# A change to a kernel

A Trainium2 kernel in Tile for eight cores. Each change is traced through the code before it is run; then its result is given, and at the end why.

## The inputs

From the reference program:

~~~python
kernel_name = 'mk_flamingo_gated_d2_seqx_r4_b24d50'
~~~

The reference program's inputs, by name, type and shape, before any split over the cores:

~~~text
x: bfloat16 [8, 112, 1024]
ctx_4096: bfloat16 [8, 375, 1024]
g_xattn: bfloat16 [2]
g_ffn: bfloat16 [2]
L0_xattn_Wq: bfloat16 [1024, 4096]
L0_xattn_Wk: bfloat16 [1024, 1024]
L0_xattn_Wv: bfloat16 [1024, 1024]
L0_xattn_Wo: bfloat16 [4096, 1024]
L0_xattn_q_norm_w: bfloat16 [128]
L0_xattn_k_norm_w: bfloat16 [128]
L0_ffn_weight: bfloat16 [1024, 1024]
L1_xattn_Wq: bfloat16 [1536, 1024]
L1_xattn_Wk: bfloat16 [384, 1024]
L1_xattn_Wv: bfloat16 [384, 1024]
L1_xattn_Wo: bfloat16 [1024, 1536]
L1_ffn_A: bfloat16 [8, 16, 1024]
L1_ffn_B: bfloat16 [8, 1024, 16]
L1_ffn_Wr: bfloat16 [8, 1024]
L1_ffn_br: bfloat16 [8]
~~~

## The kernel

This version passes the check below.

~~~python
import concourse.bass as bass
from concourse import mybir
from concourse.kernels.custom_comms.operand import get_peer_info
from concourse.libnrt import ArmIdentity
from concourse.masks import make_identity
AF = mybir.ActivationFunctionType
ALU = mybir.AluOpType
AX = mybir.AxisListType
BF = mybir.dt.bfloat16
F32 = mybir.dt.float32
L0 = 16
X0 = 128
NQ = 112
NC_ = 375
NKV = NQ + NC_
D = 1024
G0 = 8
HD1 = 96
def input_shard_spec():
    b = ("core_a", "core_b", "hbm")
    return {"x": (b, None, None), "ctx_4096": (b, None, None)}
def _bcast_rows(ap, parts, n, offset=0):
    return bass.AP(tensor=ap.tensor, offset=ap.offset + offset, ap=[[0, parts], [1, n]])
def kernel(tc, ins, outs):
    nc = tc.nc
    x = ins["x"][0]
    ctx = ins["ctx_4096"][0]
    out = outs[0]
    v, s, t, gp, sp = nc.vector, nc.scalar, nc.tensor, nc.gpsimd, nc.sync
    with tc.sbuf_pool(name="const", bufs=1) as cp, \
         tc.sbuf_pool(name="w", bufs=1) as wp, \
         tc.sbuf_pool(name="act", bufs=1) as ap_, \
         tc.sbuf_pool(name="ring", bufs=2) as rp, \
         tc.psum_pool(name="ps", bufs=1) as pp:
        def psum(tag, bufs, shape=(128, 512), dt=F32, name=None):
            return pp.tile(list(shape), dt, tag=tag, bufs=bufs, name=name or tag)
        sched = tc.manual_schedule(engines={mybir.EngineType.PE, mybir.EngineType.DVE, mybir.EngineType.SP, mybir.EngineType.Pool, mybir.EngineType.Activation})
        sched.__enter__()
        sync_dep = mybir.DependencyInfo(mybir.DependencyClass.Sync, mybir.DependencyReason.DATA)
        wq_hist = []
        def wload(out_, in_, lag=3):
            d = gp.dma_start(out=out_, in_=in_)
            if len(wq_hist) >= lag:
                tc.add_manual_dep(d.ins, wq_hist[-lag].ins.name, sync_dep, reason="bound the queued weight traffic")
            if not wq_hist:
                tc.add_manual_dep(d.ins, x_load.ins.name, sync_dep, reason="the context goes first")
            wq_hist.append(d)
        RB = 12
        def wtile(shape, name, dt=BF):
            return wp.tile(shape, dt, tag="w0", bufs=RB, name=name)
        xT = ap_.tile([128, 8, NQ], BF, name="xT")
        hT = ap_.tile([128, 8, 512], BF, name="hT")
        xin = ap_.tile([128, 4, D], BF, tag="kvB", name="xin")
        crows = [128, 128, NC_ - 256]
        sp.dma_start(out=xin[:, 0:2, :], in_=ctx[0:256, :].rearrange("(j p) d -> p j d", p=128))
        x_load = sp.dma_start(out=xin[0:NQ, 3, :], in_=x[:, :])
        ident = cp.tile([128, 128], BF, name="ident")
        make_identity(nc, ident[:])
        g4 = cp.tile([128, 4], BF, name="g4")
        s.dma_start(out=g4[:, 0:2], in_=_bcast_rows(ins["g_xattn"][:], 128, 2))
        s.dma_start(out=g4[:, 2:4], in_=_bcast_rows(ins["g_ffn"][:], 128, 2))
        qkw = cp.tile([128, 2], BF, name="qkw")
        brb = cp.tile([NQ, 8], BF, name="brb")
        wr = cp.tile([8, D], BF, name="wr")
        wk_src = ins["L0_xattn_Wk"].rearrange("(k p) n -> p k n", p=128)
        wk0 = []
        for c in range(2):
            w_ = wtile([128, 8, 512], "wk0")
            for e in range(2):
                if (c, e) == (0, 0):
                    sp.dma_start(out=w_[:, :, 0:256], in_=wk_src[:, :, 0:256])
                    sp.dma_start(out=xin[0:crows[2], 2, :], in_=ctx[256:NC_, :])
                else:
                    wload(w_[:, :, 256 * e:256 * e + 256], wk_src[:, :, 512 * c + 256 * e:512 * c + 256 * e + 256], lag=8)
            wk0.append(w_)
            if c == 0:
                gp.dma_start(out=qkw[:, 0:1], in_=ins["L0_xattn_q_norm_w"][:].rearrange("(p o) -> p o", o=1))
                gp.dma_start(out=qkw[:, 1:2], in_=ins["L0_xattn_k_norm_w"][:].rearrange("(p o) -> p o", o=1))
        wq_src = ins["L0_xattn_Wq"].rearrange("(k p) n -> p k n", p=128)
        wo_src = ins["L0_xattn_Wo"].rearrange("(c p) n -> p c n", p=128)
        wqs, wos = {}, {}
        def load_wq(g):
            wq = wqs[g] = wtile([128, 8, 512], "wq")
            for e in range(2):
                wload(wq[:, :, 256 * e:256 * e + 256], wq_src[:, :, 512 * g + 256 * e:512 * g + 256 * e + 256])
        def load_wo(g):
            wo = wos[g] = wtile([128, 4, D], "wo")
            for e in range(2):
                wload(wo[:, 2 * e:2 * e + 2, :], wo_src[:, 4 * g + 2 * e:4 * g + 2 * e + 2, :])
        load_wq(0)
        wv0 = []
        wv_src = ins["L0_xattn_Wv"].rearrange("(k p) n -> p k n", p=128)
        for c in range(2):
            w_ = wtile([128, 8, 512], "wv0")
            for e in range(2):
                wload(w_[:, :, 256 * e:256 * e + 256], wv_src[:, :, 512 * c + 256 * e:512 * c + 256 * e + 256])
            wv0.append(w_)
            if c == 0:
                load_wq(1)
                load_wo(0)
        ones_mean = cp.tile([128, 128], BF, name="ones_mean")
        v.memset(ones_mean[:], 1.0 / D)
        ones = cp.tile([128, 128], BF, name="ones")
        v.memset(ones[:], 1.0)
        eps = cp.tile([128, 3], F32, name="eps")
        v.memset(eps[:, 0:1], 1e-5)
        v.memset(eps[:, 1:2], 1e-6)
        v.memset(eps[:, 2:3], 128.0 * 1e-6)
        tg = cp.tile([128, 4], F32, name="tg")
        s.activation(out=tg[:], in_=g4[:], func=AF.Tanh)
        s.preload_act_table_set("natural_log_exp_and_others")
        tg16 = cp.tile([128, 1], F32, name="tg16")
        wqk = cp.tile([128, 1], F32, name="wqk")
        P = [cp.tile([NQ, 4, 512], BF, name=f"P{i}") for i in range(3)]
        for p_ in P:
            v.memset(p_[:, :, 0:L0], 0.0)
            v.memset(p_[:, :, L0 + NKV:512], 0.0)
        v.memset(hT[:, :, 0:L0], 0.0)
        h1 = ap_.tile([128, 8, 128], BF, name="h1")
        v.memset(h1[:, :, 0:L0], 0.0)
        class LayerNorm:
            def mean(self, src, tag, xc=None, sq=None):
                mp = psum(tag, 1, name="mp")
                for k in range(8):
                    t.matmul(mp[:, 0:NQ], ones_mean[:], src[:, k, :], start=k == 0, stop=k == 7)
                self.xc = xc if xc is not None else rp.tile([128, 8, NQ], BF, tag="xc", bufs=1, name="xc")[:]
                for i in (0, 4):
                    v.tensor_tensor(out=self.xc[:, i:i + 4, :], in0=src[:, i:i + 4, :], in1=mp[:, 0:NQ].unsqueeze(1).broadcast_to([128, 4, NQ]), op=ALU.subtract)
                self.sq = sq if sq is not None else rp.tile([128, 8, NQ], BF, tag="sq", bufs=1, name="sq")[:]
                for i in (0, 4):
                    s.activation(out=self.sq[:, i:i + 4, :], in_=self.xc[:, i:i + 4, :], func=AF.Square)
            def var(self, tag):
                vp = psum(tag, 1, name="vp")
                for k in range(8):
                    t.matmul(vp[:, 0:NQ], ones_mean[:], self.sq[:, k, :], start=k == 0, stop=k == 7)
                lnv = rp.tile([128, NQ], F32, tag="lnv", bufs=1, name="lnv")
                s.activation(out=lnv[:], in_=vp[:, 0:NQ], func=AF.Ln, bias=eps[:, 0:1])
                self.rstd = rp.tile([128, NQ], F32, tag="rstd", bufs=1, name="rstd")
                s.activation(out=self.rstd[:], in_=lnv[:], func=AF.Exp, scale=-0.5)
            def normed(self, dst):
                v.tensor_tensor(out=dst, in0=self.xc, in1=self.rstd[:].unsqueeze(1).broadcast_to([128, 8, NQ]), op=ALU.mult)
        filler = []
        def fill(ns):
            while filler and ns > 0:
                cost, fn = filler.pop(0)
                fn()
                ns -= cost
        KT = ap_.tile([128, 8, 512], BF, tag="kvA", name="KT")
        V0 = ap_.tile([128, 4, D], BF, tag="kvB", name="V0")
        kps, ksqs = {}, {}
        def k_ctx(h, lo=0, hi=NC_):
            if lo == 0:
                kps[h] = psum("sc", 3, name="kp") if h % 5 < 3 else psum("o", 2, name="kp")
            for k in range(8):
                t.matmul(kps[h][:, NQ + lo:NQ + hi], wk0[h // 4][:, k, 128 * (h % 4):128 * (h % 4) + 128], hT[:, k, X0 + lo:X0 + hi], start=k == 0, stop=k == 7)
        def k_lat(h):
            kp = kps[h]
            for k in range(8):
                t.matmul(kp[:, 0:NQ], wk0[h // 4][:, k, 128 * (h % 4):128 * (h % 4) + 128], hT[:, k, L0:X0], start=k == 0, stop=k == 7)
            ksq = ksqs[h] = rp.tile([128, NKV], BF, tag="ksq", name="ksq")
            s.activation(out=ksq[:], in_=kp[:, 0:NKV], func=AF.Square)
        def k_norm(h):
            kp = kps[h]
            ss = psum(("q", "av")[h % 2], 1, name="ss")
            t.matmul(ss[:, 0:NKV], ones[:], ksqs[h][:], start=True, stop=True)
            rk = rp.tile([128, NKV], F32, tag="rk", name="rk")
            s.activation(out=rk[:], in_=ss[:, 0:NKV], func=AF.Ln, scale=1.0 / 128.0, bias=eps[:, 1:2])
            s.activation(out=rk[:], in_=rk[:], func=AF.Exp, scale=-0.5)
            v.scalar_tensor_tensor(out=KT[:, h, 0:NKV], in0=kp[:, 0:NKV], scalar=wqk[:], in1=rk[:], op0=ALU.mult, op1=ALU.mult)
        def queue_proj(cost, mm, evac, tag="fl", bufs=1):
            box = []
            def step(k):
                if k == 0:
                    box.append(psum(tag, bufs, name="flp"))
                mm(box[0], k)
                if k == 7:
                    evac(box[0])
            for k in range(8):
                filler.append((cost, lambda k=k: step(k)))
        tok = lambda j: slice(128 * j, min(128 * j + 128, L0 + NKV))
        rows_of = lambda j: min(128, L0 + NKV - 128 * j)
        def q_v0(j, c, tag, bufs):
            rows = rows_of(j)
            def mm(p_, k):
                t.matmul(p_[0:rows, :], hT[:, k, tok(j)], wv0[c][:, k, :], start=k == 0, stop=k == 7)
            def evac(p_):
                if c == 0 and j < 2:
                    v.tensor_copy(out=V0[0:rows, j, 0:512], in_=p_[0:rows, :])
                else:
                    s.copy(out=V0[0:rows, j, 512 * c:512 * c + 512], in_=p_[0:rows, :])
            queue_proj(263, mm, evac, tag, bufs)
        QTs, rqs, PTs = {}, {}, {}
        last_turn = [None]
        qps, qsqs, smx, ATs = {}, {}, {}, {}
        def q_proj(g, half):
            wq = wqs[g]
            if half == 0:
                qps[g] = psum("q", 1, name="qp")
            qp = qps[g]
            for h in (2 * half, 2 * half + 1):
                for k in range(8):
                    t.matmul(qp[:, NQ * h:NQ * h + NQ], wq[:, k, 128 * h:128 * h + 128], hT[:, k, L0:X0], start=k == 0, stop=k == 7)
            if half == 1:
                qsq = qsqs[g] = rp.tile([128, 4 * NQ], BF, tag="qsq", name="qsq")
                s.activation(out=qsq[:], in_=qp[:, 0:4 * NQ], func=AF.Square)
                QT = QTs[g] = rp.tile([128, 4 * NQ], BF, tag="QT", name="QT")
                v.tensor_copy(out=QT[:], in_=qp[:, 0:4 * NQ])
        def q_norm(g):
            qsq = qsqs[g]
            qn = psum("av", 1, name="qn")
            for h in range(4):
                t.matmul(qn[0:NQ, h:h + 1], qsq[:, NQ * h:NQ * h + NQ], ones[:, 0:1], start=True, stop=True)
            lnq = rp.tile([NQ, 4], F32, tag="lnq", name="lnq")
            s.activation(out=lnq[:], in_=qn[0:NQ, 0:4], func=AF.Ln, bias=eps[0:NQ, 2:3])
            rq = rqs[g] = rp.tile([NQ, 4], F32, tag="rq", name="rq")
            s.activation(out=rq[:], in_=lnq[:], func=AF.Exp, scale=-0.5)
        def sm_tiles(key):
            smx[key] = [rp.tile([NQ, 4], F32, tag=n, name=n) for n in ("mx", "nb", "sm", "ri")]
        keys = slice(L0, L0 + NKV)
        def score0(g, h):
            if h == 0:
                sm_tiles(g)
            mx, nb, sm, ri = smx[g]
            Pt, sca = P[g % 3], rqs[g][:, h:h + 1]
            sc = psum("sc", 3, name="sc")
            t.matmul(sc[0:NQ, 0:NKV], QTs[g][:, NQ * h:NQ * h + NQ], KT[:, g, 0:NKV], start=True, stop=True)
            v.tensor_reduce(out=mx[:, h:h + 1], in_=sc[0:NQ, 0:NKV], op=ALU.max, axis=AX.X)
            v.tensor_scalar(out=nb[:, h:h + 1], in0=mx[:, h:h + 1], scalar1=sca, scalar2=-1.0, op0=ALU.mult, op1=ALU.mult)
            s.activation(out=Pt[:, h, keys], in_=sc[0:NQ, 0:NKV], func=AF.Exp, bias=nb[:, h:h + 1], scale=sca, accum_out=sm[:, h:h + 1])
        def norm0(g, h):
            _, _, sm, ri = smx[g]
            Pt = P[g % 3]
            v.reciprocal(out=ri[:, h:h + 1], in_=sm[:, h:h + 1])
            v.tensor_scalar(out=Pt[:, h, keys], in0=Pt[:, h, keys], scalar1=ri[:, h:h + 1], scalar2=None, op0=ALU.mult)
            n = 2 if g >= G0 - 2 else 4
            if h % n == n - 1:
                if h < 4 - n or n == 4:
                    PTs[g] = rp.tile([128, 16, NQ], BF, tag="PT", bufs=2, name="PT")
                last_turn[0] = sp.dma_start_transpose(out=PTs[g][:, 4 * (h + 1 - n):4 * (h + 1), :], in_=Pt[:, h + 1 - n:h + 1, :].rearrange("p h c -> p (h c)"))
                if (g, h) == (G0 - 2, 3):
                    last_wf()
        def attend(g):
            PTv = PTs[g][:].rearrange("p (h j) q -> p j h q", j=4)
            av = psum("av", 1, name="av")
            for j in range(4):
                rows = rows_of(j)
                t.matmul(av[:, 0:4 * NQ].rearrange("p (h q) -> p h q", h=4), V0[0:rows, j, 128 * g:128 * g + 128], PTv[0:rows, j], start=j == 0, stop=j == 3)
            AT = ATs[g] = rp.tile([128, 4 * NQ], BF, tag="AT", name="AT")
            s.copy(out=AT[:], in_=av[:, 0:4 * NQ])
        def o_mm(g, h, n):
            o_ = (oA, oB)[n // 4]
            t.matmul(o_[:, NQ * (n % 4):NQ * (n % 4) + NQ], wos[g][:, h, 128 * n:128 * n + 128], ATs[g][:, NQ * h:NQ * h + NQ],
                     start=(g == 0 and h == 0 and n % 4 == 0), stop=(g == G0 - 1 and h == 3), skip_group_check=True)
        def o_proj(g, half):
            for h in (2 * half, 2 * half + 1):
                for n in range(8):
                    o_mm(g, h, n)
        LAG = 2
        wa = wp.tile([128, 8, 144], BF, name="wa")
        wk1 = wp.tile([128, 8, 384], BF, name="wk1")
        wv1 = wp.tile([128, 8, 384], BF, name="wv1")
        load_wo(1)
        for w_, nm in ((wk1, "Wk"), (wv1, "Wv")):
            d = sp.dma_start_transpose(out=w_[:], in_=ins["L1_xattn_" + nm][:, :])
            tc.add_manual_dep(d.ins, wq_hist[-3].ins.name, sync_dep, reason="the first layer's weights go first")
        for g in range(2, G0):
            load_wq(g)
            load_wo(g)
        wf = []
        wf_src = ins["L0_ffn_weight"].rearrange("(k p) n -> p k n", p=128)
        for c in range(2):
            w_ = wtile([128, 8, 512], "wf")
            for e in range(2 - c):
                wload(w_[:, :, 256 * e:256 * e + 256], wf_src[:, :, 512 * c + 256 * e:512 * c + 256 * e + 256])
            wf.append(w_)
        def last_wf():
            wload(wf[1][:, :, 256:512], wf_src[:, :, 768:1024])
            tc.add_manual_dep(wq_hist[-1].ins, last_turn[0].ins.name, sync_dep, reason="behind the attention's transposes")
            gp.dma_start(out=brb[:], in_=_bcast_rows(ins["L1_ffn_br"][:], NQ, 8))
            gp.dma_start(out=wr[:], in_=ins["L1_ffn_Wr"][:, :])
        wq1 = []
        def load_q1():
            c = len(wq1)
            wq1.append(wtile([128, 8, 384], "wq1"))
            sp.dma_start_transpose(out=wq1[c][:], in_=ins["L1_xattn_Wq"][384 * c:384 * c + 384, :])
        KT1 = ap_.tile([HD1, 4, NKV], BF, name="KT1")
        V1 = ap_.tile([128, 4, 384], BF, name="V1")
        def q_k1(c, tag="fl", bufs=1):
            def mm(p_, k):
                t.matmul(p_[:, 0:NC_], wk1[:, k, 128 * c:128 * c + 128], hT[:, k, X0:L0 + NKV], start=k == 0, stop=k == 7)
            def evac(p_):
                i = 0
                while i < 4:
                    n = 4 * c + i
                    h, to = divmod(n, 3)
                    size = 1
                    while i + size < 4 and to + size < 3 and (i, to) in ((0, 0), (2, 0)) and size < (4, 2)[i // 2]:
                        size += 1
                    s.copy(out=KT1[32 * to:32 * to + 32 * size, h, NQ:NKV], in_=p_[32 * i:32 * i + 32 * size, 0:NC_])
                    i += size
            queue_proj(193, mm, evac, tag, bufs)
        def q_v1(j, tag="fl", bufs=1):
            rows = rows_of(j)
            def mm(p_, k):
                t.matmul(p_[0:rows, 0:384], hT[:, k, tok(j)], wv1[:, k, :], start=k == 0, stop=k == 7)
            def evac(p_):
                s.copy(out=V1[0:rows, j, :], in_=p_[0:rows, 0:384])
            queue_proj(198, mm, evac, tag, bufs)
        for j in range(4):
            q_v0(j, 0, *(("fl", 1) if j in (0, 3) else ("o", 2)))
        for j in range(4):
            q_v0(j, 1, *(("fl", 1) if j else ("o", 2)))
        def turn_in(j, rows, dst, tag):
            tp = psum(tag, 1, shape=(128, 8, 128), dt=BF, name="tin")
            for k in range(8):
                t.transpose(tp[:, k, 0:rows], xin[0:rows, j, 128 * k:128 * k + 128], ident[0:rows, 0:rows])
            v.tensor_copy(out=dst, in_=tp[:, :, 0:rows])
        ln0 = LayerNorm()
        place = lambda j: hT[:, :, X0 + 128 * j:X0 + 128 * j + crows[j]]
        turn_in(0, 128, place(0), "fl")
        turn_in(1, 128, place(1), "av")
        turn_in(3, NQ, xT[:], "fl")
        k_ctx(0, 0, 256)
        ln0.mean(xT, "q")
        turn_in(2, crows[2], place(2), "av")
        k_ctx(1, 0, 256)
        k_ctx(0, 256)
        k_ctx(1, 256)
        ln0.var("q")
        ln0.normed(hT[:, :, L0:X0])
        k_ctx(2)
        k_ctx(3)
        v.tensor_tensor(out=wqk[:], in0=qkw[:, 0:1], in1=qkw[:, 1:2], op=ALU.mult)
        v.tensor_scalar(out=tg16[:], in0=tg[:, 3:4], scalar1=16.0, scalar2=None, op0=ALU.mult)
        for h in range(8):
            k_lat(h)
            if h > 0:
                k_norm(h - 1)
            if 0 < h < 5:
                k_ctx(h + 3)
            if h > 4:
                fill(800)
        k_norm(7)
        q_proj(0, 0)
        q_proj(0, 1)
        fill(1050)
        q_norm(0)
        budget = {0: (1050, 1050, 1050), 1: (1050, 1050, 1050), 6: (772, 772, 0), 7: (0, 772, 0)}
        for g in range(G0):
            if g == 6:
                q_v1(1)
                q_v1(2)
                q_v1(3, "sc", 3)
                q_k1(0)
                q_k1(1, "sc", 3)
                q_k1(2, "sc", 3)
            score0(g, 0)
            if g == G0 - 1:
                fill(772)
                attend(g - LAG)
            score0(g, 1)
            norm0(g, 0)
            fill(budget.get(g, (1050, 1050, 0))[0])
            if g < G0 - 1:
                q_proj(g + 1, 0)
            if LAG <= g < G0 - 1:
                attend(g - LAG)
            score0(g, 2)
            norm0(g, 1)
            if g < G0 - 1:
                q_proj(g + 1, 1)
            fill(budget.get(g, (1050, 1050, 0))[1])
            score0(g, 3)
            norm0(g, 2)
            if g == LAG:
                oA = psum("o", 2, name="oA")
                oB = psum("o", 2, name="oB")
            if g >= LAG:
                o_proj(g - LAG, 0)
            fill(budget.get(g, (0, 0, 0))[2])
            if g < G0 - 1:
                q_norm(g + 1)
            norm0(g, 3)
            if g >= LAG:
                o_proj(g - LAG, 1)
        fill(4 * 198)
        attend(G0 - 2)
        fill(4 * 198)
        o_proj(G0 - 2, 0)
        o_proj(G0 - 2, 1)
        fill(6 * 193)
        attend(G0 - 1)
        fill(4 * 193)
        for p in range(2):
            for h in range(4):
                for n in range(4 * p, 4 * p + 4):
                    o_mm(G0 - 1, h, n)
        ws = rp.tile([128, 2, 8], F32, name="ws")
        wm = rp.tile([128, 8], BF, name="wm")
        junk = rp.tile([128, 8, NQ], BF, tag="sq", bufs=1, name="junk")
        def row_sums(eng, c, k):
            if eng is s:
                s.activation(out=junk[:].rearrange("p k q -> p (k q)")[:, 0:512], in_=wf[c][:, k, :], func=AF.Copy, accum_out=ws[:, c, k:k + 1])
            else:
                v.tensor_reduce(out=ws[:, c, k:k + 1], in_=wf[c][:, k, :], op=ALU.add, axis=AX.X)
        for k in range(10):
            row_sums(v, k // 8, k % 8)
        for k in range(2, 6):
            row_sums(s, 1, k)
        for _ in range(4):
            load_q1()
        wo1 = []
        for c in range(3):
            w_ = wtile([128, 4, D], "wo1")
            d_wo = sp.dma_start_transpose(out=w_[:], in_=ins["L1_xattn_Wo"][:, 512 * c:512 * c + 512])
            wo1.append(w_)
        sp.dma_start_transpose(out=wa[:, :, 0:128], in_=ins["L1_ffn_A"].rearrange("h r d -> (h r) d"))
        x1b = ap_.tile([128, 8, NQ], BF, name="x1b")
        x1f = ap_.tile([128, 8, NQ], F32, name="x1f")
        x2f = ap_.tile([128, 8, NQ], F32, name="x2f")
        halves = lambda a, b: [(p_[:, 0:4 * NQ].rearrange("p (n q) -> p n q", n=4), slice(4 * i, 4 * i + 4)) for i, p_ in enumerate((a, b))]
        for pv, sl in halves(oA, oB):
            v.scalar_tensor_tensor(out=x1b[:, sl, :], in0=pv, scalar=tg[:, 0:1], in1=xT[:, sl, :], op0=ALU.mult, op1=ALU.add)
        wrp = psum("av", 1, shape=(128, 8, 8), dt=BF, name="wrp")
        for k in range(8):
            t.transpose(wrp[:, k, :], wr[:, 128 * k:128 * k + 128], ident[0:8, 0:8])
        fill(400)
        l1 = LayerNorm()
        l1.mean(x1b, "q")
        v.tensor_copy(out=wa[:, :, 128:136], in_=wrp[:])
        for k in range(6, 8):
            row_sums(v, 1, k)
        v.tensor_tensor(out=ws[:, 0, :], in0=ws[:, 0, :], in1=ws[:, 1, :], op=ALU.add)
        v.tensor_scalar(out=wm[:], in0=ws[:, 0, :], scalar1=1.0 / D, scalar2=None, op0=ALU.mult)
        fill(570)
        wb = wp.tile([128, D], BF, name="wb")
        fA, fB, fC = [psum("sc", 3, name=n) for n in ("fA", "fB", "fC")]
        f_parts = [(fA, 0, 4), (fB, 4, 6), (fC, 6, 8)]
        def ffn0(n, ks):
            f_, lo_, _ = f_parts[0 if n < 4 else 1 if n < 6 else 2]
            i = n - lo_
            for k in ks:
                t.matmul(f_[:, NQ * i:NQ * i + NQ], wf[n // 4][:, k, 128 * (n % 4):128 * (n % 4) + 128], l1.xc[:, k, :],
                         start=(k == 0 and i == 0), stop=k == 7, skip_group_check=True)
        lo4, hi4 = range(4), range(4, 8)
        for n in range(4):
            ffn0(n, lo4)
        l1.var("q")
        rs = rp.tile([128, NQ], F32, name="rs")
        v.tensor_scalar(out=rs[:], in0=l1.rstd[:], scalar1=tg[:, 2:3], scalar2=None, op0=ALU.mult)
        for n in range(4):
            ffn0(n, hi4)
        fm = psum("av", 1, name="fm")
        for k in range(8):
            t.matmul(fm[:, 0:NQ], wm[:, k:k + 1].broadcast_to([128, 128]), l1.xc[:, k, :], start=k == 0, stop=k == 7)
        rsfm = rp.tile([128, NQ], BF, name="rsfm")
        v.tensor_tensor(out=rsfm[:], in0=fm[:, 0:NQ], in1=rs[:], op=ALU.mult)
        xe = rp.tile([128, 8, NQ], BF, tag="sq", bufs=1, name="xe")
        for i in (0, 4):
            v.tensor_tensor(out=xe[:, i:i + 4, :], in0=l1.xc[:, i:i + 4, :], in1=rsfm[:].unsqueeze(1).broadcast_to([128, 4, NQ]), op=ALU.subtract)
        for n in range(4, 8):
            ffn0(n, range(8))
        sq2 = wtile([128, 8, 128], "sq2")
        gp.memset(sq2[:, :, 0:L0], 0.0)
        l2 = LayerNorm()
        l2.xc, l2.sq = h1[:, :, L0:X0], sq2[:, :, L0:X0]
        for p_, lo_, hi_ in f_parts:
            sl = slice(lo_, hi_)
            v.tensor_tensor(out=x2f[:, sl, :], in0=p_[:, 0:NQ * (hi_ - lo_)].rearrange("p (n q) -> p n q", q=NQ), in1=rs[:].unsqueeze(1).broadcast_to([128, hi_ - lo_, NQ]), op=ALU.mult)
            v.tensor_tensor(out=l2.xc[:, sl, :], in0=x2f[:, sl, :], in1=xe[:, sl, :], op=ALU.add)
            s.activation(out=l2.sq[:, sl, :], in_=l2.xc[:, sl, :], func=AF.Square)
        for pv, sl in halves(oA, oB):
            v.scalar_tensor_tensor(out=x1f[:, sl, :], in0=pv, scalar=tg[:, 0:1], in1=xT[:, sl, :], op0=ALU.mult, op1=ALU.add)
            gp.tensor_tensor(out=x2f[:, sl, :], in0=x2f[:, sl, :], in1=x1f[:, sl, :], op=ALU.add)
        fill(400)
        wac = wp.tile([128, 8, 138], BF, name="wac")
        bl = wp.tile([128, 8, 8, 16], BF, name="bl")
        for c in range(8):
            d = gp.dma_start(out=bl[:, c], in_=ins["L1_ffn_B"][:, 128 * c:128 * c + 128, :].rearrange("h o r -> o h r"))
            if c == 0:
                tc.add_manual_dep(d.ins, d_wo.ins.name, sync_dep, reason="behind the attention's transposes")
        gp.memset(wac[:, :, 136:137], 1.0 / D)
        gp.memset(wac[:, :, 137:138], -1.0 / D)
        ca = rp.tile([128, NKV], F32, tag="rk", name="ca")
        def centre_a():
            csp = psum("sc", 3, name="csp")
            for k in range(8):
                t.matmul(csp[:, 0:136], ones_mean[:], wa[:, k, 0:136], start=k == 0, stop=k == 7)
            s.copy(out=ca[:, 0:136], in_=csp[:, 0:136])
            gp.tensor_tensor(out=wac[:, :, 0:136], in0=wa[:, :, 0:136], in1=ca[:, 0:136].unsqueeze(1).broadcast_to([128, 8, 136]), op=ALU.subtract)
        def turn_b():
            wbp = psum("sc", 3, shape=(128, 1024), dt=BF, name="wbp")
            for c in range(8):
                t.transpose(wbp[:, 128 * c:128 * c + 128], bl[:, c].rearrange("p h r -> p (h r)"), ident[:])
            return lambda: s.activation(out=wb[:], in_=wbp[:], func=AF.Copy, scale=tg16[:])
        q1ps = {}
        def q1_proj(g, hs, ks=range(8)):
            if hs[0] == 0 and ks[0] == 0:
                q1ps[g] = psum(("fl", "q")[g % 2], 1, name="qp1")
            qp = q1ps[g]
            for h in hs:
                for k in ks:
                    t.matmul(qp[0:HD1, NQ * h:NQ * h + NQ], wq1[g][:, k, HD1 * h:HD1 * h + HD1], l2.xc[:, k, :],
                             start=(k == 0 and h == 0), stop=k == 7, skip_group_check=True)
        def q1_scale(g):
            QT = QTs[8 + g] = rp.tile([128, 4 * NQ], BF, tag="QT", name="QT1")
            v.tensor_tensor(out=QT[0:HD1, :].rearrange("p (h q) -> p h q", h=4), in0=q1ps[g][0:HD1, 0:4 * NQ].rearrange("p (h q) -> p h q", h=4),
                            in1=rs1[0:HD1, :].unsqueeze(1).broadcast_to([HD1, 4, NQ]), op=ALU.mult)
        k1ps = {}
        def k1_lat(h, ks=range(8)):
            if ks[0] == 0:
                k1ps[h] = psum("av", 1, name="kp1l")
            kp = k1ps[h]
            for k in ks:
                t.matmul(kp[0:HD1, 0:NQ], wk1[:, k, HD1 * h:HD1 * h + HD1], l2.xc[:, k, :], start=k == 0, stop=k == 7)
        def k1_scale(h):
            v.tensor_tensor(out=KT1[:, h, 0:NQ], in0=k1ps[h][0:HD1, 0:NQ], in1=l2.rstd[0:HD1, :], op=ALU.mult)
        def gated_inverse(g):
            ri = smx[8 + g][3]
            v.reciprocal(out=ri[:], in_=smx[8 + g][2][:])
            v.tensor_scalar(out=ri[:], in0=ri[:], scalar1=tg[0:NQ, 1:2], scalar2=None, op0=ALU.mult)
        def score1(g, h):
            if h == 0:
                sm_tiles(8 + g)
                PTs[8 + g] = rp.tile([128, 16, NQ], BF, tag="PT", bufs=2, name="PT1")
            mx, nb, sm, ri = smx[8 + g]
            Pt = P[g % 3]
            i = 4 * g + h
            sc = psum("sc", 3, name="sc1") if i % 5 < 3 else psum("o", 2, name="sc1")
            t.matmul(sc[0:NQ, 0:NKV], QTs[8 + g][0:HD1, NQ * h:NQ * h + NQ], KT1[:, g, :], start=True, stop=True)
            v.tensor_reduce(out=nb[:, h:h + 1], in_=sc[0:NQ, 0:NKV], op=ALU.max, axis=AX.X, negate=True)
            s.activation(out=Pt[:, h, keys], in_=sc[0:NQ, 0:NKV], func=AF.Exp, bias=nb[:, h:h + 1], accum_out=sm[:, h:h + 1])
            if h == 1 and g > 0:
                gated_inverse(g - 1)
            if h % 2 == 1:
                sp.dma_start_transpose(out=PTs[8 + g][:, 4 * h - 4:4 * h + 4, :], in_=Pt[:, h - 1:h + 1, :].rearrange("p h c -> p (h c)"))
        A1 = ap_.tile([128, 12, NQ], BF, name="A1")
        ats, avs = {}, {}
        def attend1(g, hs=(0, 1, 2, 3)):
            PT = PTs[8 + g]
            if hs[0] == 0:
                avs[g] = psum("av", 1, name="av1")
            av = avs[g]
            for h in hs:
                for j in range(4):
                    rows = rows_of(j)
                    t.matmul(av[0:NQ, HD1 * h:HD1 * h + HD1], PT[0:rows, 4 * h + j, :], V1[0:rows, j, HD1 * g:HD1 * g + HD1], start=j == 0, stop=j == 3)
            if hs[-1] == 3:
                ri, sm = smx[8 + g][3], smx[8 + g][2]
                if g == 3:
                    gated_inverse(g)
                at = ats[g] = rp.tile([NQ, 384], BF, tag="at", name="at")
                v.tensor_tensor(out=at[:].rearrange("p (h d) -> p h d", h=4), in0=av[0:NQ, 0:384].rearrange("p (h d) -> p h d", h=4),
                                in1=ri[:].unsqueeze(2).broadcast_to([NQ, 4, HD1]), op=ALU.mult)
        def turn1(g):
            tp = psum(("fl", "q")[g % 2], 1, shape=(128, 3, NQ), dt=BF, name="atp")
            for c in range(3):
                t.transpose(tp[:, c, :], ats[g][:, 128 * c:128 * c + 128], ident[0:NQ, 0:NQ])
            s.copy(out=A1[:, 3 * g:3 * g + 3, :], in_=tp[:])
        rs1 = rp.tile([128, NQ], F32, name="rs1")
        k1_lat(0, lo4)
        q1_proj(0, (0, 1, 2, 3), lo4)
        for ks in ((4, 5), (6, 7)):
            k1_lat(0, ks)
            q1_proj(0, (0, 1, 2, 3), ks)
        l2.var("q")
        vc = psum("o", 2, name="vc")
        for k in range(8):
            t.matmul(vc[:, 0:1], sq2[:, k, :], ones_mean[:, 0:1], start=k == 0, stop=k == 7)
        rv = rp.tile([128, 1], F32, name="rv")
        s.activation(out=rv[:], in_=vc[:, 0:1], func=AF.Ln, bias=eps[:, 0:1])
        s.activation(out=rv[:], in_=rv[:], func=AF.Exp, scale=-0.5)
        v.tensor_scalar(out=rs1[:], in0=l2.rstd[:], scalar1=float(HD1) ** -0.5, scalar2=None, op0=ALU.mult)
        fill(10000)
        k1_scale(0)
        q1_scale(0)
        q1_proj(1, (0, 1))
        k1_lat(1)
        k1_scale(1)
        score1(0, 0)
        q1_proj(1, (2,))
        score1(0, 1)
        q1_proj(1, (3,))
        score1(0, 2)
        q1_scale(1)
        k1_lat(2)
        k1_scale(2)
        score1(0, 3)
        q1_proj(2, (0,))
        score1(1, 0)
        q1_proj(2, (1,))
        score1(1, 1)
        q1_proj(2, (2,))
        score1(1, 2)
        q1_proj(2, (3,))
        q1_scale(2)
        k1_lat(3)
        k1_scale(3)
        score1(1, 3)
        q1_proj(3, (0,))
        score1(2, 0)
        q1_proj(3, (1,))
        score1(2, 1)
        q1_proj(3, (2, 3))
        q1_scale(3)
        vp = psum("av", 1, name="vp1l")
        for k in range(8):
            t.matmul(vp[:, 0:384], h1[:, k, :], wv1[:, k, :], start=k == 0, stop=k == 7)
        s.activation(out=V1[:, 0, :], in_=vp[:, 0:384], func=AF.Copy, scale=rv[:])
        o1ps = {}
        def o1(g, ns):
            for n in ns:
                b_ = 2 if n > 5 else n // 4
                if o1ps.get(b_) is None:
                    o1ps[b_] = psum("sc", 3, name="o1") if b_ == 2 else psum("o", 2, name="o1")
                for k in range(3 * g, 3 * g + 3):
                    t.matmul(o1ps[b_][:, NQ * (n % 4):NQ * (n % 4) + NQ], wo1[k // 4][:, k % 4, 128 * n:128 * n + 128], A1[:, k, :],
                             start=(k == 0 and n in (0, 4, 6)), stop=k == 11, skip_group_check=True)
        x3T = wtile([128, 8, NQ], "x3T")
        sq3 = wtile([128, 8, NQ], "sq3")
        def x3_part(lo_, hi_):
            p_ = o1ps[2 if lo_ > 5 else lo_ // 4][:, NQ * (lo_ % 4):NQ * (lo_ % 4) + NQ * (hi_ - lo_)].rearrange("p (n q) -> p n q", q=NQ)
            v.tensor_tensor(out=x3T[:, lo_:hi_, :], in0=p_, in1=x2f[:, lo_:hi_, :], op=ALU.add)
            s.activation(out=sq3[:, lo_:hi_, :], in_=x3T[:, lo_:hi_, :], func=AF.Square)
        score1(2, 2)
        score1(2, 3)
        score1(3, 0)
        attend1(0)
        score1(3, 1)
        score1(3, 2)
        centre_a()
        turn1(0)
        attend1(1)
        score1(3, 3)
        o1(0, range(4))
        turn1(1)
        o1(0, range(4, 8))
        attend1(2)
        o1(1, range(4))
        turn1(2)
        o1(1, range(4, 6))
        attend1(3)
        o1(2, range(4))
        turn1(3)
        turn_b()()
        o1(1, range(6, 8))
        o1(2, range(4, 6))
        o1(3, range(4))
        x3_part(0, 4)
        o1(2, range(6, 8))
        o1(3, range(4, 6))
        x3_part(4, 6)
        o1(3, range(6, 8))
        x3_part(6, 8)
        lo = psum("av", 1, name="lo")
        e2 = psum("q", 1, name="e2")
        for k in range(8):
            t.matmul(lo[0:NQ, 0:138], x3T[:, k, :], wac[:, k, :], start=k == 0, stop=k == 7)
        for k in range(8):
            t.matmul(e2[0:NQ, 0:1], sq3[:, k, :], ones_mean[:, 0:1], start=k == 0, stop=k == 7)
        ops = [psum("sc", 3, name="rows") for _ in range(2)]
        for k in range(8):
            t.matmul(ops[k // 4][0:NQ, 128 * (k % 4):128 * (k % 4) + 128], x3T[:, k, :], ident[:], start=k % 4 == 0, stop=False, skip_group_check=True)
        mq = rp.tile([NQ, 2], F32, name="mq")
        v.tensor_copy(out=mq[:], in_=lo[0:NQ, 136:138])
        v.tensor_tensor(out=mq[:, 0:1], in0=mq[:, 0:1], in1=mq[:, 1:2], op=ALU.mult)
        r3 = rp.tile([NQ, 1], F32, name="r3")
        v.tensor_scalar(out=r3[:], in0=e2[0:NQ, 0:1], scalar1=mq[:, 0:1], scalar2=0.0, op0=ALU.add, op1=ALU.max)
        s.activation(out=r3[:], in_=r3[:], func=AF.Ln, bias=eps[0:NQ, 0:1])
        s.activation(out=r3[:], in_=r3[:], func=AF.Exp, scale=-0.5)
        lg = rp.tile([NQ, 8], F32, name="lg")
        v.scalar_tensor_tensor(out=lg[:], in0=lo[0:NQ, 128:136], scalar=r3[:], in1=brb[:], op0=ALU.mult, op1=ALU.add)
        lm = rp.tile([NQ, 1], F32, name="lm")
        v.tensor_reduce(out=lm[:], in_=lg[:], op=ALU.max, axis=AX.X, negate=True)
        lr = rp.tile([128, NKV], F32, tag="rk", name="lr")[0:NQ, 0:128].rearrange("p (h r) -> p h r", h=8)
        s.activation(out=lr, in_=lo[0:NQ, 0:128].rearrange("p (h r) -> p h r", h=8), func=AF.Copy, scale=r3[:])
        le = rp.tile([NQ, 8], F32, name="le")
        ls = rp.tile([NQ, 1], F32, name="ls")
        s.activation(out=le[:], in_=lg[:], func=AF.Exp, bias=lm[:], accum_out=ls[:])
        li = rp.tile([NQ, 1], F32, name="li")
        v.reciprocal(out=li[:], in_=ls[:])
        lw = rp.tile([NQ, 8, 16], BF, name="lw")
        v.scalar_tensor_tensor(out=lw[:], in0=lr, scalar=li[:], in1=le[:].unsqueeze(2).broadcast_to([NQ, 8, 16]), op0=ALU.mult, op1=ALU.mult)
        lt = psum("fl", 1, shape=(128, NQ), dt=BF, name="lt")
        t.transpose(lt[:], lw[:].rearrange("p h r -> p (h r)"), ident[0:NQ, 0:NQ])
        lT = rp.tile([128, NQ], BF, name="lT")
        v.tensor_copy(out=lT[:], in_=lt[:])
        res = [wtile([NQ, 512], f"res{c}") for c in range(2)]
        every = [ap_.tile([NQ, 8, 512], BF, tag=("kvA", "kvB")[c], name=f"every{c}") for c in range(2)]
        for c in range(2):
            t.matmul(ops[c][0:NQ, :], lT[:], wb[:, 512 * c:512 * c + 512], start=False, stop=True, skip_group_check=True)
            s.copy(out=res[c][:, 0:256], in_=ops[c][0:NQ, 0:256])
            v.tensor_copy(out=res[c][:, 256:512], in_=ops[c][0:NQ, 256:512])
        sched.__exit__(None, None, None)
        with tc.collective(replica_groups=[list(range(8))], shared_outs=[e[:] for e in every], sems=2) as cc:
            for arm in tc.SwitchCoreId([mybir.EngineType.Pool, mybir.EngineType.SP, mybir.EngineType.Activation], n=128):
                r = arm.logical % 8
                chip = {a.logical % 8: a.pa for k in range(8) for a in [ArmIdentity(int(arm) // 8 * 8 + k, n=128)]}
                if r == 0:
                    arrivals = sum(get_peer_info(chip[i], arm.pa).peer_dma_mask.bit_count() for i in range(1, 8))
                    cc.wait_entry_barrier(synchronizes=[])
                    for c in range(2):
                        sp.dma_start(out=out[0, :, 512 * c:512 * c + 512], in_=res[c][:])
                    for c in range(2):
                        cc.wait_inc(cc.sems[c], arrivals, acquire=[every[c][:]])
                    for c in range(2):
                        sl = slice(512 * c, 512 * c + 512)
                        for i in (1, 4):
                            n = slice(i, min(i + 4, 8) if i == 4 else 4)
                            (sp, s)[c].dma_start(out=out[n, :, sl].rearrange("r p f -> p r f"), in_=every[c][:, n, :])
                else:
                    peer = get_peer_info(arm.pa, chip[0])
                    for c in range(2):
                        cc.remote_dma(every[c][:, r, :], res[c][:], remote_sem=cc.sems[c], pid=peer.peer_pid,
                                      routing_id=peer.peer_routing_id, dma_engine_mask=peer.peer_dma_mask)
~~~

## The check

Each version is built for the chip and then run in the instruction-level simulator with its race detector on. The run must end, and the outputs must be finite and agree with the reference within bounds. A version can fail by a data race, a semaphore race, a deadlock, NaN or inf, wrong values, a read of memory that it has not written, or a refusal by the build. The simulator fills memory that was never written with NaN and refuses most reads of bytes that still belong to an earlier tile. Tile gives a tile its slot at its first write; tiles of one tag take their slots in the order in which the code first writes them, while other ready work may be reordered; a deadlock over slots is found when the kernel is built.

## Change 1, to the kernel above

~~~diff
--- before.py
+++ after.py
@@ -571,40 +571,44 @@
         s.activation(out=rv[:], in_=vc[:, 0:1], func=AF.Ln, bias=eps[:, 0:1])
         s.activation(out=rv[:], in_=rv[:], func=AF.Exp, scale=-0.5)
         v.tensor_scalar(out=rs1[:], in0=l2.rstd[:], scalar1=float(HD1) ** -0.5, scalar2=None, op0=ALU.mult)
-        fill(10000)
+        fill(400)
         k1_scale(0)
         q1_scale(0)
         q1_proj(1, (0, 1))
+        score1(0, 0)
+        fill(10000)
+        score1(0, 1)
         k1_lat(1)
         k1_scale(1)
-        score1(0, 0)
         q1_proj(1, (2,))
-        score1(0, 1)
+        score1(0, 2)
         q1_proj(1, (3,))
-        score1(0, 2)
         q1_scale(1)
+        score1(0, 3)
         k1_lat(2)
         k1_scale(2)
-        score1(0, 3)
+        score1(1, 0)
         q1_proj(2, (0,))
-        score1(1, 0)
+        score1(1, 1)
         q1_proj(2, (1,))
-        score1(1, 1)
-        q1_proj(2, (2,))
         score1(1, 2)
-        q1_proj(2, (3,))
+        q1_proj(2, (2, 3))
         q1_scale(2)
+        score1(1, 3)
         k1_lat(3)
         k1_scale(3)
-        score1(1, 3)
+        score1(2, 0)
         q1_proj(3, (0,))
-        score1(2, 0)
+        score1(2, 1)
         q1_proj(3, (1,))
-        score1(2, 1)
+        score1(2, 2)
         q1_proj(3, (2, 3))
         q1_scale(3)
+        score1(2, 3)
         vp = psum("av", 1, name="vp1l")
         for k in range(8):
+            if k == 4:
+                score1(3, 0)
             t.matmul(vp[:, 0:384], h1[:, k, :], wv1[:, k, :], start=k == 0, stop=k == 7)
         s.activation(out=V1[:, 0, :], in_=vp[:, 0:384], func=AF.Copy, scale=rv[:])
         o1ps = {}
@@ -622,11 +626,8 @@
             p_ = o1ps[2 if lo_ > 5 else lo_ // 4][:, NQ * (lo_ % 4):NQ * (lo_ % 4) + NQ * (hi_ - lo_)].rearrange("p (n q) -> p n q", q=NQ)
             v.tensor_tensor(out=x3T[:, lo_:hi_, :], in0=p_, in1=x2f[:, lo_:hi_, :], op=ALU.add)
             s.activation(out=sq3[:, lo_:hi_, :], in_=x3T[:, lo_:hi_, :], func=AF.Square)
-        score1(2, 2)
-        score1(2, 3)
-        score1(3, 0)
+        score1(3, 1)
         attend1(0)
-        score1(3, 1)
         score1(3, 2)
         centre_a()
         turn1(0)
~~~

### Trace

1. Hunks.
   - `fill(10000)` becomes `fill(400)`, with the rest drained after `score1(0, 0)`. This touches "sc" PSUM, KT1 and V1.
   - Scores move relative to `q1_proj`, `k1_lat` and `q1_scale`. This touches tags QT, "fl", "q", "av", "sc", "o", nb, sm, ri, PT and the P buffers.
   - `score1(3, 0)` moves inside the `vp` matmul loop at k == 4.
   - `score1(2, 2)` and `score1(2, 3)` move earlier, and `score1(3, 1)` now precedes `attend1(0)`.

2. Is KT1 head 0 complete at `score1(0, 0)`? The 64 V0 steps are gone by g = 4. At g = 6, 24 `q_v1` and 24 `q_k1` steps are queued. Pops are 4+4 at g = 6 and 4+4 at g = 7, then 4, 4, 6, 4, then `fill(400)` 3, `fill(570)` 3, `fill(400)` 3, which makes 43. The new `fill(400)` pops 3 more: 46 of 48. The two left are k = 6, 7 of `q_k1(2)`, which evacuates n = 8..11, heads 2 (third part) and 3. Head 0 columns NQ:NKV came from `q_k1(0)`, ended at step 32, and columns 0:NQ come from `k1_scale(0)`, printed before the score. Reads are covered.

3. Does the unfinished "flp" starve tag "sc"? Three slots: fA, fB, fC were last read by the x2f products, before flp started at step 41. Score i = 0 takes a second slot; flp ends in `fill(10000)` before i = 1. No starvation. The later order, i = 0..14, csp, 15, is unchanged; the "o" scores i = 3, 4 follow the last read of vc.

4. QT has two slots. QTs[10] is first written by `q1_scale(2)` after `score1(1, 2)`; its predecessor QTs[8] was last read by `score1(0, 3)`. QTs[11] is written after `score1(2, 2)`; QTs[9] ended at `score1(1, 3)`. Heads 1, 2 and 3 of KT1 are scaled before `score1(1, 0)`, `score1(2, 0)` and `score1(3, 0)`. In "av", each `k1_scale(h)` follows its own `k1_lat(h)` and precedes the next tile. These hold.

5. The `vp` loop: `score1(3, 0)` at k == 4 puts a matmul in another bank ("sc", i = 12) between accumulating matmuls of `vp`. By the PSUM page of the Trainium skill, `first_mm` clears bits only in its own bank, so the vp sum survives. P[0] is rewritten after T(0,1) of the SP transposes, a dependency Tile tracks.

6. PT has two slots. PTs[10] is first written by the SP transpose in `score1(2, 1)`; it needs PTs[8] released by `attend1(0)`. SP alone waits there. Does PE before `attend1(0)` need a later transpose? Scores 2,2 to 3,1 write P[2] and P[0]; the P[0] halves need T(0,1), already past. No cycle from this tag.

7. Tags nb, sm and ri come from `rp.tile([NQ, 4], F32, tag=n, name=n)` in `rp`, bufs=2. sm[11] is first written in `score1(3, 0)` over sm[9], last read by `gated_inverse(1)` in `score1(2, 1)`; that is earlier. nb[11] likewise follows `score1(1, 3)`.

8. What of ri? It is first written by `v.reciprocal(out=ri[:], ...)` in `gated_inverse`, called from `if h == 1 and g > 0: gated_inverse(g - 1)`. So ri[8] is written at `score1(1, 1)`, ri[9] at `score1(2, 1)`, ri[10] at `score1(3, 1)`. The last reader of ri[8] is the vector multiply in `attend1(0)`, `in1=ri[:].unsqueeze(2)...`; that of ri[9] is in `attend1(1)`.
   In the old order `attend1(0)` stood before `score1(3, 1)`, so ri[8] was released in time. In the new order `score1(3, 1)` comes first: both slots hold ri[8] and ri[9], and ri[10] asks for a third.

9. Can DVE step past that reciprocal? `tc.manual_schedule` lists `EngineType.DVE`, so its instructions keep code order. The reciprocal waits for the release of ri[8]; the release waits for the `attend1(0)` multiply; that multiply is behind the reciprocal on the same engine. The cycle closes on every schedule.

10. Remaining: attends 1 to 3, the turns and o1 keep their order; `gated_inverse(3)` stays in `attend1(3)`. No second fault shows there.

11. Forecast: the early-score reads are all covered, but tag "ri" needs three live tiles in two slots, with the freeing read behind the waiting write on DVE. The slot deadlock is certain and should be found at build time, before any numeric result.

Verdict before the run: it deadlocks (chance of passing: 3 in 100).

### Result

The version deadlocked.

~~~text
concourse.bass_interp.DeadlockException: Deadlock detected!
Tile ri_2036 (needed by I-2118, InstReciprocal from kernel.py::520) is waiting for a slot of tag 'ri' (without tag= or offset=, a tile's tag is its name) of pool 'ring' (bufs=2); all of that tag's slots are held by ri_1899, ri_1966.
Tile PT1_2102 (needed by I-2120, InstDmaTransposeAnt from kernel.py::536) is waiting for a slot of tag 'PT' of pool 'ring' (bufs=2); all of that tag's slots are held by PT1_1967, PT1_2037.
If the tiles on a line above must be live at the same time, raise bufs= for their tag or give some of them another tag.
Core 0, ins I-2119, InstTensorScalarPtr from kernel.py::521 deadlocked waiting for instruction I-2118, InstReciprocal from kernel.py::520 to complete in instruction I-2119
Core 0, ins I-2139, InstTensorTensor from kernel.py::553 deadlocked waiting for instruction I-2119, InstTensorScalarPtr from kernel.py::521 to start in instruction I-2139
Core 0, ins I-2142, InstTensorReduce from kernel.py::531 deadlocked waiting for instruction I-2139, InstTensorTensor from kernel.py::553 to start in instruction I-2142
Core 0, ins I-2143, InstActivation from kernel.py::532 deadlocked waiting for instruction I-2142, InstTensorReduce from kernel.py::531 to complete in instruction I-2143
Core 0, ins I-2153, InstTensorCopy from kernel.py::489 deadlocked waiting for instruction I-2143, InstActivation from kernel.py::532 to start in instruction I-2153
Core 0, ins I-2154, InstTensorTensor from kernel.py::490 deadlocked waiting for instruction I-2153, InstTensorCopy from kernel.py::489 to complete in instruction I-2154
Core 0, ins I-2156, InstMatmult from kernel.py::558 deadlocked waiting for instruction I-2139, InstTensorTensor from kernel.py::553 to complete in instruction I-2156
Core 0, ins I-2157, InstMatmult from kernel.py::558 deadlocked waiting for instruction I-2139, InstTensorTensor from kernel.py::553 to complete in instruction I-2157
[cut]
~~~

## Trying a fix

Steps 8 and 9 found this: ri_2036 is ri[10], awaited by reciprocal I-2118, ri_1899 and ri_1966 are ri[8] and ri[9], and I-2139 is the freeing `attend1(0)` multiply. The repair delays the inverse to h == 2, preserving the new score order.

~~~diff
--- before.py
+++ after.py
@@ -531,5 +531,5 @@
             v.tensor_reduce(out=nb[:, h:h + 1], in_=sc[0:NQ, 0:NKV], op=ALU.max, axis=AX.X, negate=True)
             s.activation(out=Pt[:, h, keys], in_=sc[0:NQ, 0:NKV], func=AF.Exp, bias=nb[:, h:h + 1], accum_out=sm[:, h:h + 1])
-            if h == 1 and g > 0:
+            if h == 2 and g > 0:
                 gated_inverse(g - 1)
             if h % 2 == 1:
~~~

ri[10] is now first written in `score1(3, 2)`, behind the multiply of `attend1(0)` on DVE; ri[11] still follows `attend1(1)`. The inverse of sm[9] moves to `score1(2, 2)`, still before sm[11] in `score1(3, 0)`. The PT1_2102 wait should clear once `attend1(1)` runs, since only SP stands there. The main risk is a second fault hidden among the moved scores, and none shows in the recount. Chance of passing: 90 in 100.

The patched version passed the check.

The run confirms that the slot cycle is gone and that no second fault lay behind it in this check; the patched version was not run on a chip. The patch cures the fault for the check, and keeps every score where the change put it. It gives up the earlier place of the inverses in `score1(1, 1)` and `score1(2, 1)` too, which were no fault. Putting `attend1(0)` back before `score1(3, 1)` is another place to mend; no run tested it.

## Why change 1 failed

The deciding rule, a slot taken at first write and freed after the last use, comes from the check's text and the message. In the passing kernel `attend1(0)` stood before `score1(3, 1)`, and so before the reciprocal that first writes ri[10]; that order protected the same lines.

On a chip. The build stops while the instructions are being ordered, so no program exists and nothing reaches a chip.

The trace in hindsight. Steps 8 and 9 decided it, and they hold. The recount of the fills in step 2 agrees: 16 steps by the end of g = 7, 34 after the next four fills, 43 before the change's `fill(400)`, 46 after it, of 48. Step 1 named V1 among what the split of `fill(10000)` touches; by that count all 24 `q_v1` steps are gone before it, and the moved steps are only those of `q_k1(2)`, which write KT1. Step 9 took from the name `tc.manual_schedule` that vector code order is kept; its definition is not printed, and I-2139 waiting for I-2119 to start bears it out. Step 6 held that PT makes no cycle of its own. The message lists PT1_2102 against PT1_1967 and PT1_2037, and the patched version passed with the PT lines and its bufs=2 untouched, so that wait was a consequence of the one on ri.

To carry over. When a software pipeline is made one stage deeper, list for each ring tag the first write and last use of every tile in the new order, helper calls such as `gated_inverse` included, and check that no first write needing a slot precedes, on an engine kept in order, the use that frees it or anything which that use waits for.
